# A change to a kernel

A Trainium2 kernel in Tile for eight cores. Each change is traced through the code before it is run; then its result is given, and at the end why.

## The inputs

From the reference program:

~~~python
kernel_name = 'mk_xattn_seq_d1_seqx_r8_c16d22'
~~~

The reference program's inputs, by name, type and shape, before any split over the cores:

~~~text
x: bfloat16 [128, 64, 128]
ctx_1024: bfloat16 [128, 64, 128]
mask_BxS2_ff1: bfloat16 [128, 64]
L0_xattn_w_q: bfloat16 [128, 1024]
L0_xattn_w_k: bfloat16 [128, 1024]
L0_xattn_w_v: bfloat16 [128, 1024]
L0_xattn_w_r: bfloat16 [128, 1024]
L0_xattn_mlp_w: bfloat16 [1024, 128]
L0_xattn_u1: bfloat16 [1, 16, 1, 64]
L0_xattn_u2: bfloat16 [1, 16, 1, 64]
L0_xattn_R: bfloat16 [128, 128]
L0_xattn_ln_gamma: bfloat16 [128]
L0_xattn_ln_beta: bfloat16 [128]
~~~

## The kernel

This version passes the check below.

~~~python
from concourse import mybir, bass
F32 = mybir.dt.float32
BF = mybir.dt.bfloat16
ALU = mybir.AluOpType
ACTF = mybir.ActivationFunctionType
AX = mybir.AxisListType
def input_shard_spec():
    return {"ctx_1024": (None, ("core_a", "core_b", "hbm"), None)}
def kernel(tc, ins, outs):
    nc = tc.nc
    out = outs[0]
    x = ins["x"]
    ctx = ins["ctx_1024"]
    maskin = ins["mask_BxS2_ff1"]
    R = ins["L0_xattn_R"]
    u1 = ins["L0_xattn_u1"]
    u2 = ins["L0_xattn_u2"]
    pid = nc.sync.partition_id()
    with (
        tc.tile_pool(name="const", bufs=1) as cp,
        tc.tile_pool(name="stage", bufs=1) as stg,
        tc.tile_pool(name="kv", bufs=2) as kvp,
        tc.tile_pool(name="work", bufs=2) as wk,
        tc.tile_pool(name="psS", bufs=2, space=bass.MemoryType.PSUM) as psS,
        tc.tile_pool(name="psM", bufs=4, space=bass.MemoryType.PSUM) as psM,
    ):
        xq = cp.tile([128, 8, 128], BF, name="xq")
        cx = cp.tile([128, 8, 128], BF, name="cx")
        xk = cp.tile([128, 8, 128], BF, name="xk")
        wq = cp.tile([128, 1024], BF, name="wq")
        wkk = cp.tile([128, 1024], BF, name="wkk")
        wv = cp.tile([128, 1024], BF, name="wv")
        wr = cp.tile([128, 1024], BF, name="wr")
        rr = cp.tile([16, 128], BF, name="rr")
        ur = cp.tile([4, 64], BF, name="ur")
        mw = cp.tile([128, 16, 128], BF, name="mw")
        msk = cp.tile([128, 64], BF, name="msk")
        gb = cp.tile([128, 2, 128], BF, name="gb")
        xr = cp.tile([128, 2, 4, 128], BF, name="xr")
        nc.sync.dma_start(out=cx[:], in_=ctx[:, :, :])
        nc.scalar.dma_start(out=wkk[:], in_=ins["L0_xattn_w_k"][:, :])
        nc.scalar.dma_start(out=wq[:], in_=ins["L0_xattn_w_q"][:, :])
        nc.scalar.dma_start(out=wr[:], in_=ins["L0_xattn_w_r"][:, :])
        nc.sync.dma_start(out=xq[:, 0:4, :], in_=x[:, bass.ds(pid * 4, 4), :])
        for hh in range(2):
            nc.sync.dma_start(out=rr[8 * hh:8 * hh + 8, :], in_=R[bass.ds(pid * 8 + 64 * hh, 8), :])
        for k, u in enumerate((u1, u2)):
            for hh in range(2):
                nc.sync.dma_start(out=ur[2 * k + hh:2 * k + hh + 1, :], in_=u[0, bass.ds(pid + 8 * hh, 1), 0, :])
        nc.scalar.dma_start(out=wv[:], in_=ins["L0_xattn_w_v"][:, :])
        nc.sync.dma_start(out=xq[:, 4:8, :], in_=x[:, bass.ds(pid * 4 + 32, 4), :])
        nc.sync.dma_start(out=xk[:], in_=x[:, bass.ds(pid * 8, 8), :])
        def late_loads():
            nc.sync.dma_start(out=msk[:], in_=maskin[:, :])
            for half in range(2):
                nc.sync.dma_start(out=mw[64 * half:64 * half + 64], in_=ins["L0_xattn_mlp_w"].rearrange("(c d) m -> d c m", d=64))
            nc.sync.dma_start(out=gb[:, 0, :], in_=ins["L0_xattn_ln_gamma"][None, :].to_broadcast([128, 128]))
            nc.sync.dma_start(out=gb[:, 1, :], in_=ins["L0_xattn_ln_beta"][None, :].to_broadcast([128, 128]))
            for hh in range(2):
                for g in range(4):
                    nc.sync.dma_start(out=xr[:, hh, g, :], in_=x[32 * g:32 * g + 32, bass.ds(pid * 4 + 32 * hh, 4), :])
        idn = cp.tile([128, 128], BF, name="idn")
        nc.gpsimd.memset(idn[:], 0.0)
        nc.gpsimd.affine_select(out=idn[:], in_=idn[:], pattern=[[-1, 128]], base=0, channel_multiplier=1,
                                compare_op=ALU.not_equal, fill=1.0)
        prm = cp.tile([128, 128], BF, name="prm")
        for t in range(2):
            nc.vector.tensor_copy(
                prm[:, 64 * t:64 * t + 64].rearrange("p (r b s) -> p r s b", r=2, s=2),
                idn[:].rearrange("p (r s t b) -> p t r s b", r=2, s=2, t=2)[:, t])
        pac = cp.tile([128, 128], BF, name="pac")
        nc.vector.tensor_copy(pac[:].rearrange("p (t c a) -> p t a c", t=2, a=4),
                              idn[:].rearrange("p (t a c) -> p t a c", t=2, a=4))
        wrm = cp.tile([128, 512], BF, name="wrm")
        nc.vector.memset(wrm[:], 0.0)
        ones = cp.tile([64, 128], F32, name="ones")
        nc.vector.memset(ones[:], -0.125 / 64.0)
        RW = cp.tile([128, 2, 192], BF, name="RW")
        nc.vector.memset(RW[:], 0.0)
        vts = [kvp.tile([128, 64, 160], BF, name="vt") for _ in range(2)]
        for vt in vts:
            nc.gpsimd.memset(vt[:, :, 15:16], 1.0)
            nc.gpsimd.memset(vt[:, :, 95:96], 1.0)
        def warm(n):
            pw = psM.tile([128, 512], F32, name="m")
            for _ in range(n):
                nc.tensor.matmul(pw[:], idn[:], wrm[:], start=True, stop=True)
        def transpose(src, t0, n, name):
            dst = cp.tile([128, n, 128], BF, name=name)
            pt = psM.tile([128, 1024], BF, name="m")
            for t in range(n):
                nc.tensor.transpose(pt[:, t * 128:(t + 1) * 128], src[:, t0 + t, :], prm[:])
            nc.vector.tensor_copy(dst[:].rearrange("p t b -> p (t b)"), pt[:, 0:n * 128])
            return dst
        uf = cp.tile([128, 4], F32, name="uf")
        du = cp.tile([128, 2], F32, name="du")
        nb = cp.tile([128, 2], F32, name="nb")
        def u_cols():
            pt = psM.tile([128, 512], F32, name="m")
            for half in range(2):
                nc.tensor.matmul(pt[64 * half:64 * half + 64, 0:4], ur[:], idn[0:4, 0:4], start=True, stop=True)
            nc.vector.tensor_copy(uf[:], pt[:, 0:4])
            nc.vector.tensor_tensor(du[:], uf[:, 2:4], uf[:, 0:2], ALU.subtract)
        def r_proj():
            rT = cp.tile([128, 16], BF, name="rT")
            pt = psM.tile([128, 1024], BF, name="m")
            nc.tensor.transpose(pt[:, 0:16], rr[:], idn[0:16, 0:16])
            nc.vector.tensor_copy(rT[:], pt[:, 0:16])
            pr = psM.tile([128, 512], F32, name="m")
            for c in range(16):
                for half in range(2):
                    nc.tensor.matmul(pr[64 * half:64 * half + 64, c * 16:(c + 1) * 16], wr[:, c * 64:(c + 1) * 64], rT[:],
                                     start=True, stop=True)
            for hh in range(2):
                nc.vector.tensor_copy(
                    RW[:, hh, 0:128].rearrange("p (t c) -> p t c", c=16),
                    pr[:, 0:256].rearrange("p (c h t) -> p h t c", c=16, h=2)[:, hh])
        def center(hh, q2):
            pc = psS.tile([128, 2, 512], F32, name="S")
            pcv = pc[0:64].rearrange("p k (n j) -> p (k n) j", n=4)
            for n in range(8):
                i = 8 * n + 3
                nc.tensor.matmul(pcv[:, n, :], q2[0:64, i, :], RW[0:64, hh, 63 - i:191 - i], start=True, stop=True)
            c8 = wk.tile([64, 8], F32, name="c8")
            cw = wk.tile([64, 2], F32, name="cw")
            nc.vector.tensor_reduce(c8[:], pcv, axis=AX.X, op=ALU.max)
            nc.vector.tensor_reduce(cw[:, 0:1], c8[:], axis=AX.X, op=ALU.max)
            nc.vector.tensor_reduce(cw[:, 1:2], c8[:], axis=AX.X, op=ALU.min)
            nc.vector.tensor_scalar(cw[:, 1:2], cw[:, 1:2], 0.22, None, op0=ALU.mult)
            nc.vector.scalar_tensor_tensor(cw[:, 0:1], cw[:, 0:1], 0.78, cw[:, 1:2], op0=ALU.mult, op1=ALU.add)
            pb = psM.tile([128, 512], F32, name="m")
            nc.tensor.matmul(pb[:, 0:1], ones[:], cw[:, 0:1], start=True, stop=True)
            nc.vector.tensor_copy(nb[:, hh:hh + 1], pb[:, 0:1])
        mT = cp.tile([128, 64], F32, name="mT")
        def mask_t():
            mp = cp.tile([128, 2, 64], BF, name="mp")
            for k in range(2):
                nc.vector.tensor_copy(mp[:, k], msk[:])
            pt = psM.tile([128, 1024], BF, name="m")
            nc.tensor.transpose(pt[:, 0:128], mp[:].rearrange("p k i -> p (k i)"), prm[:])
            nc.vector.tensor_copy(mT[0:64, :], pt[0:64, 0:64])
            nc.vector.tensor_copy(mT[64:128, :], pt[64:128, 64:128])
        load = {"a": 0.0, "d": 0.0}
        def evac(dst, src):
            if load["d"] + 0.598 < load["a"] + 0.478:
                load["d"] += 0.598
                nc.vector.tensor_copy(dst, src)
            else:
                load["a"] += 0.478
                nc.scalar.activation(dst, src, ACTF.Copy)
        def q_units(hh, xT, t0, q1, q2):
            def unit(c2):
                p = psM.tile([128, 512], F32, name="m")
                for k in range(2):
                    c = c2 * 2 + k
                    for bset in range(2):
                        nc.tensor.matmul(p[64 * bset:64 * bset + 64, k * 256:(k + 1) * 256], wq[:, c * 64:(c + 1) * 64],
                                         xT[:, t0:t0 + 4, 64 * bset:64 * bset + 64], start=True, stop=True)
                qa = q1[:].rearrange("p (a c) b -> p c a b", c=16)[:, 2 * c2:2 * c2 + 2]
                qb = q2[:].rearrange("p (a c) b -> p c a b", c=16)[:, 2 * c2:2 * c2 + 2]
                load["a"] += 0.571
                load["d"] += 0.2
                nc.scalar.activation(qa, p[:].rearrange("p (c a b) -> p c a b", c=2, a=4), ACTF.Identity,
                                     bias=uf[:, hh:hh + 1])
                for k in range(2):
                    nc.vector.tensor_scalar(qb[:, k], qa[:, k], du[:, hh:hh + 1], None, op0=ALU.add)
            return [lambda c2=c2: unit(c2) for c2 in range(8)]
        def kv_units(w, hT, dst):
            def unit(c):
                p = psM.tile([128, 512], F32, name="m")
                for bset in range(2):
                    nc.tensor.matmul(p[64 * bset:64 * bset + 64, :], w[:, c * 64:(c + 1) * 64],
                                     hT[:, :, 64 * bset:64 * bset + 64], start=True, stop=True)
                evac(dst[:].rearrange("p b (t c) -> p c t b", c=16)[:, c], p[:].rearrange("p (t b) -> p t b", b=64))
            return [lambda c=c: unit(c) for c in range(16)]
        def v_turn(vs, vt):
            vv = vt[:].rearrange("p b (s e) -> p s b e", s=2)
            for bset in range(2):
                nc.sync.dma_start_transpose(vv[:, bset, :, 16:80], vs[64 * bset:64 * bset + 64].rearrange("p b j -> p (b j)"))
        def scores(hh, g, ih, q1, q2, kt, P, fill):
            S = psS.tile([128, 2, 16, 32], F32, name="S")
            for il in range(32):
                i = ih * 32 + il
                for bset in range(2):
                    nc.tensor.matmul(S[:, bset, :, il], RW[64 * bset:64 * bset + 64, hh, 63 - i:191 - i],
                                     q2[64 * bset:64 * bset + 64, i, g * 16:(g + 1) * 16],
                                     start=(il == 0), stop=False, skip_group_check=True)
            fill(0)
            for b in range(16):
                for bset in range(2):
                    nc.tensor.matmul(S[:, bset, b, :], kt[64 * bset:64 * bset + 64, g * 16 + b, :],
                                     q1[64 * bset:64 * bset + 64, ih * 32:(ih + 1) * 32, g * 16 + b],
                                     start=False, stop=(b == 15), skip_group_check=True)
            load["a"] += 1.0
            nc.scalar.activation(P[:, :, :, ih * 32:(ih + 1) * 32], S[:], ACTF.Exp, bias=nb[:, hh:hh + 1], scale=0.125)
            fill(1)
        def causal(P):
            pm = P[64:128].rearrange("p s b i -> p (s b) i")
            nc.gpsimd.affine_select(out=pm, in_=pm, pattern=[[0, 32], [1, 64]], base=0,
                                    channel_multiplier=-1, compare_op=ALU.is_ge, fill=0.0)
        recs = cp.tile([128, 2, 64], F32, name="recs")
        recm = cp.tile([128, 2, 64], F32, name="recm")
        def pv(hh, b0, n, Ps, vt, att):
            O = psM.tile([128, 7, 65], F32, name="m")
            for k in range(n):
                b = b0 + k
                P = Ps[b // 16]
                for bset in range(2):
                    nc.tensor.matmul(O[64 * bset:64 * bset + 64, k, :], P[:, bset, b % 16, :],
                                     vt[:, b, 80 * bset + 15:80 * bset + 80], start=True, stop=True)
            load["d"] += 0.7
            rs = recs[:, hh, b0:b0 + n]
            rm = recm[:, hh, b0:b0 + n]
            nc.vector.reciprocal(rs, O[:, 0:n, 0])
            nc.vector.tensor_tensor(rm, rs, mT[:, b0:b0 + n], ALU.mult)
            nc.vector.tensor_tensor(att[:, b0:b0 + n, :], O[:, 0:n, 1:65], rm[:, :, None].to_broadcast([128, n, 64]), ALU.mult)
        Z = cp.tile([128, 8, 128], BF, name="Z")
        def out_round(hh, rd, att):
            AT = wk.tile([128, 16, 2, 16, 4], BF, name="AT")
            ga = att[:, rd * 32:(rd + 1) * 32, :].rearrange("p (b s) d -> p b (s d)", s=2)
            pa = psS.tile([128, 2, 1024], BF, name="S")
            for k in range(16):
                nc.tensor.transpose(pa[:, k // 8, (k % 8) * 128:(k % 8 + 1) * 128], ga[:, k], pac[:])
            for h2 in range(2):
                nc.vector.tensor_copy(AT[:, :, :, h2 * 8:(h2 + 1) * 8, :],
                                      pa[:, h2].rearrange("p (b t c a) -> p c t b a", b=8, t=2, c=16))
            pq = psS.tile([128, 2, 512], F32, name="S")
            for c in range(16):
                for s in range(2):
                    st = AT[64 * s:64 * s + 64, c].rearrange("p t b a -> p (t b a)")
                    nc.tensor.matmul(pq[:, s, 0:128], st, mw[64 * s:64 * s + 64, c, :],
                                     start=(c == 0), stop=(c == 15))
            y = wk.tile([128, 2, 128], F32, name="y")
            st6 = wk.tile([128, 2, 6], F32, name="st6")
            mv = wk.tile([128, 2, 2], F32, name="mv")
            nc.vector.tensor_tensor(y[:], pq[:, :, 0:128], xr[:, hh, rd * 2:rd * 2 + 2, :], ALU.add)
            for s in range(2):
                nc.vector.bn_stats(st6[:, s], y[:, s])
            for s in range(2):
                nc.vector.bn_aggr(mv[:, s], st6[:, s])
            rstd = rsqrt(mv[:, :, 1])
            for s in range(2):
                nc.vector.tensor_scalar(y[:, s], y[:, s], mv[:, s, 0:1], rstd[:, s:s + 1], op0=ALU.subtract, op1=ALU.mult)
            nc.gpsimd.tensor_tensor(y[:], y[:], gb[:, 0:1, :].to_broadcast([128, 2, 128]), ALU.mult)
            nc.gpsimd.tensor_tensor(Z[:, hh * 4 + rd * 2:hh * 4 + rd * 2 + 2, :], y[:],
                                    gb[:, 1:2, :].to_broadcast([128, 2, 128]), ALU.add)
            send(hh, rd)
        def rsqrt(var):
            v = wk.tile([128, 2], F32, name="rv")
            r0 = wk.tile([128, 2], F32, name="r0")
            t0 = wk.tile([128, 2], F32, name="t0")
            nc.vector.tensor_scalar(v[:], var, 1e-5, None, op0=ALU.add)
            I32 = mybir.dt.int32
            nc.vector.tensor_scalar(t0[:].bitcast(I32), v[:].bitcast(I32), 1, None, op0=ALU.logical_shift_right)
            nc.vector.tensor_scalar(r0[:].bitcast(I32), t0[:].bitcast(I32), -1.0, float(0x5f3759df), op0=ALU.mult, op1=ALU.add)
            for k in range(2):
                nc.vector.tensor_tensor(t0[:], r0[:], r0[:], ALU.mult)
                nc.vector.scalar_tensor_tensor(t0[:], t0[:], -0.5, v[:], op0=ALU.mult, op1=ALU.mult)
                nc.vector.scalar_tensor_tensor(r0[:], t0[:], 1.5, r0[:], op0=ALU.add, op1=ALU.mult)
            return r0
        EVD = nc.dram_tensor("evd", [2, 128, 8, 4, 128], BF)
        def send(hh, rd):
            ev = EVD[hh]
            with tc.collective(replica_groups=[list(range(8))], shared_outs=[ev[64 * rd:64 * rd + 64]], sems=1) as cc:
                (recv,) = cc.sems
                inc = 0
                for s in range(2):
                    inc += cc.remote_dma_broadcast_einops(ev[64 * rd + 32 * s:64 * rd + 32 * s + 32], Z[:, hh * 4 + rd * 2 + s, :],
                                                   remote_sem=recv, repeat="R (b a) m -> S b R a m", sizes={"a": 4})
                cc.wait_inc(recv, inc, acquire=[ev[64 * rd:64 * rd + 64]])
            nc.sync.dma_start(out=out[64 * rd:64 * rd + 64, 32 * hh:32 * hh + 32, :],
                              in_=ev[64 * rd:64 * rd + 64].rearrange("b r a m -> b (r a) m"))
        fills = []
        def fill(n):
            def f(_):
                for _ in range(min(n, len(fills))):
                    fills.pop(0)()
            return f
        hd = []
        for hh in range(2):
            hd.append(dict(
                q1=kvp.tile([128, 64, 64], BF, name="q1"), q2=kvp.tile([128, 64, 64], BF, name="q2"),
                kt=kvp.tile([128, 64, 128], BF, name="kt"), vt=vts[hh],
                att=wk.tile([128, 64, 64], BF, name="att"), P={}))
        def group_scores(hh, g, n):
            d = hd[hh]
            P = wk.tile([128, 2, 16, 64], BF, name="P", bufs=3)
            d["P"][g] = P
            for ih in range(2):
                scores(hh, g, ih, d["q1"], d["q2"], d["kt"], P, fill(n))
            causal(P)
        def group_pv(hh, g):
            d = hd[hh]
            b0 = 16 * g
            for n in (6, 5, 5):
                pv(hh, b0, n, d["P"], d["vt"], d["att"])
                b0 += n
        vss = [stg.tile([128, 64, 128], BF, name="vs") for _ in range(2)]
        def chunks(l, n):
            for f in l[:n]:
                f()
            del l[:n]
        def slot(hh, s, after):
            g, ih = s // 2, s % 2
            d = hd[hh]
            if ih == 0:
                d["P"][g] = wk.tile([128, 2, 16, 64], BF, name="P", bufs=3)
            scores(hh, g, ih, d["q1"], d["q2"], d["kt"], d["P"][g], lambda _: None)
            if ih == 1:
                causal(d["P"][g])
            for f in after:
                f()
        def run():
            warm(14)
            cxT = transpose(cx, 0, 8, "cxT")
            ku = kv_units(wkk, cxT, hd[0]["kt"])
            chunks(ku, 8)
            xqT = transpose(xq, 0, 4, "xqT")
            u_cols()
            chunks(q_units(0, xqT, 0, hd[0]["q1"], hd[0]["q2"]), 8)
            r_proj()
            center(0, hd[0]["q2"])
            chunks(ku, 8)
            late_loads()
            v0 = kv_units(wv, cxT, vss[0])
            slot(0, 0, [])
            chunks(v0, 7)
            slot(0, 1, [])
            chunks(v0, 9)
            v_turn(vss[0], vts[0])
            slot(0, 2, [])
            xqT1 = transpose(xq, 4, 4, "xqT1")
            xkT = transpose(xk, 0, 8, "xkT")
            q1 = q_units(1, xqT1, 0, hd[1]["q1"], hd[1]["q2"])
            k1 = kv_units(wkk, xkT, hd[1]["kt"])
            v1 = kv_units(wv, xkT, vss[1])
            chunks(v1, 2)
            mask_t()
            slot(0, 3, [])
            chunks(v1, 7)
            slot(0, 4, [])
            chunks(v1, 7)
            v_turn(vss[1], vts[1])
            group_pv(0, 0)
            slot(0, 5, [])
            chunks(q1, 6)
            group_pv(0, 1)
            slot(0, 6, [])
            chunks(q1, 2)
            center(1, hd[1]["q2"])
            chunks(k1, 5)
            out_round(0, 0, hd[0]["att"])
            slot(0, 7, [])
            group_pv(0, 2)
            chunks(k1, 11)
            slot(1, 0, [])
            group_pv(0, 3)
            slot(1, 1, [])
            out_round(0, 1, hd[0]["att"])
            slot(1, 2, [])
            slot(1, 3, [])
            group_pv(1, 0)
            slot(1, 4, [])
            slot(1, 5, [])
            group_pv(1, 1)
            slot(1, 6, [])
            out_round(1, 0, hd[1]["att"])
            slot(1, 7, [])
            group_pv(1, 2)
            group_pv(1, 3)
            out_round(1, 1, hd[1]["att"])
        with tc.manual_schedule(engines={mybir.EngineType.PE}):
            run()
~~~

## The check

Each version is built for the chip and then run in the instruction-level simulator with its race detector on. The run must end, and the outputs must be finite and agree with the reference within bounds. A version can fail by a data race, a semaphore race, a deadlock, NaN or inf, wrong values, a read of memory that it has not written, or a refusal by the build. The simulator fills memory that was never written with NaN and refuses most reads of bytes that still belong to an earlier tile. Tile gives a tile its slot at its first write; tiles of one tag take their slots in the order in which the code first writes them, while other ready work may be reordered; a deadlock over slots is found when the kernel is built.

## Change 1, to the kernel above

~~~diff
--- before.py
+++ after.py
@@ -18,7 +18,7 @@
     pid = nc.sync.partition_id()
     with (
         tc.tile_pool(name="const", bufs=1) as cp,
-        tc.tile_pool(name="stage", bufs=1) as stg,
+        tc.tile_pool(name="stage", bufs=2) as stg,
         tc.tile_pool(name="kv", bufs=2) as kvp,
         tc.tile_pool(name="work", bufs=2) as wk,
         tc.tile_pool(name="psS", bufs=2, space=bass.MemoryType.PSUM) as psS,
@@ -34,7 +34,7 @@
         rr = cp.tile([16, 128], BF, name="rr")
         ur = cp.tile([4, 64], BF, name="ur")
         mw = cp.tile([128, 16, 128], BF, name="mw")
-        msk = cp.tile([128, 64], BF, name="msk")
+        mp = cp.tile([128, 2, 64], BF, name="mp")
         gb = cp.tile([128, 2, 128], BF, name="gb")
         xr = cp.tile([128, 2, 4, 128], BF, name="xr")
         nc.sync.dma_start(out=cx[:], in_=ctx[:, :, :])
@@ -51,7 +51,8 @@
         nc.sync.dma_start(out=xq[:, 4:8, :], in_=x[:, bass.ds(pid * 4 + 32, 4), :])
         nc.sync.dma_start(out=xk[:], in_=x[:, bass.ds(pid * 8, 8), :])
         def late_loads():
-            nc.sync.dma_start(out=msk[:], in_=maskin[:, :])
+            for k in range(2):
+                nc.sync.dma_start(out=mp[:, k], in_=maskin[:, :])
             for half in range(2):
                 nc.sync.dma_start(out=mw[64 * half:64 * half + 64], in_=ins["L0_xattn_mlp_w"].rearrange("(c d) m -> d c m", d=64))
             nc.sync.dma_start(out=gb[:, 0, :], in_=ins["L0_xattn_ln_gamma"][None, :].to_broadcast([128, 128]))
@@ -128,14 +129,13 @@
             nc.vector.tensor_reduce(cw[:, 1:2], c8[:], axis=AX.X, op=ALU.min)
             nc.vector.tensor_scalar(cw[:, 1:2], cw[:, 1:2], 0.22, None, op0=ALU.mult)
             nc.vector.scalar_tensor_tensor(cw[:, 0:1], cw[:, 0:1], 0.78, cw[:, 1:2], op0=ALU.mult, op1=ALU.add)
+            return cw
+        def center_b(hh, cw):
             pb = psM.tile([128, 512], F32, name="m")
             nc.tensor.matmul(pb[:, 0:1], ones[:], cw[:, 0:1], start=True, stop=True)
             nc.vector.tensor_copy(nb[:, hh:hh + 1], pb[:, 0:1])
         mT = cp.tile([128, 64], F32, name="mT")
         def mask_t():
-            mp = cp.tile([128, 2, 64], BF, name="mp")
-            for k in range(2):
-                nc.vector.tensor_copy(mp[:, k], msk[:])
             pt = psM.tile([128, 1024], BF, name="m")
             nc.tensor.transpose(pt[:, 0:128], mp[:].rearrange("p k i -> p (k i)"), prm[:])
             nc.vector.tensor_copy(mT[0:64, :], pt[0:64, 0:64])
@@ -177,7 +177,7 @@
             vv = vt[:].rearrange("p b (s e) -> p s b e", s=2)
             for bset in range(2):
                 nc.sync.dma_start_transpose(vv[:, bset, :, 16:80], vs[64 * bset:64 * bset + 64].rearrange("p b j -> p (b j)"))
-        def scores(hh, g, ih, q1, q2, kt, P, fill):
+        def scores(hh, g, ih, q1, q2, kt, P, mid=None):
             S = psS.tile([128, 2, 16, 32], F32, name="S")
             for il in range(32):
                 i = ih * 32 + il
@@ -185,7 +185,8 @@
                     nc.tensor.matmul(S[:, bset, :, il], RW[64 * bset:64 * bset + 64, hh, 63 - i:191 - i],
                                      q2[64 * bset:64 * bset + 64, i, g * 16:(g + 1) * 16],
                                      start=(il == 0), stop=False, skip_group_check=True)
-            fill(0)
+            if mid:
+                mid()
             for b in range(16):
                 for bset in range(2):
                     nc.tensor.matmul(S[:, bset, b, :], kt[64 * bset:64 * bset + 64, g * 16 + b, :],
@@ -193,7 +194,6 @@
                                      start=False, stop=(b == 15), skip_group_check=True)
             load["a"] += 1.0
             nc.scalar.activation(P[:, :, :, ih * 32:(ih + 1) * 32], S[:], ACTF.Exp, bias=nb[:, hh:hh + 1], scale=0.125)
-            fill(1)
         def causal(P):
             pm = P[64:128].rearrange("p s b i -> p (s b) i")
             nc.gpsimd.affine_select(out=pm, in_=pm, pattern=[[0, 32], [1, 64]], base=0,
@@ -215,26 +215,31 @@
             nc.vector.tensor_tensor(rm, rs, mT[:, b0:b0 + n], ALU.mult)
             nc.vector.tensor_tensor(att[:, b0:b0 + n, :], O[:, 0:n, 1:65], rm[:, :, None].to_broadcast([128, n, 64]), ALU.mult)
         Z = cp.tile([128, 8, 128], BF, name="Z")
-        def out_round(hh, rd, att):
+        def round_t(hh, rd):
             AT = wk.tile([128, 16, 2, 16, 4], BF, name="AT")
-            ga = att[:, rd * 32:(rd + 1) * 32, :].rearrange("p (b s) d -> p b (s d)", s=2)
-            pa = psS.tile([128, 2, 1024], BF, name="S")
-            for k in range(16):
-                nc.tensor.transpose(pa[:, k // 8, (k % 8) * 128:(k % 8 + 1) * 128], ga[:, k], pac[:])
+            ga = hd[hh]["att"][:, rd * 32:(rd + 1) * 32, :].rearrange("p (b s) d -> p b (s d)", s=2)
             for h2 in range(2):
+                pa = psM.tile([128, 1024], BF, name="m")
+                for k in range(8):
+                    nc.tensor.transpose(pa[:, k * 128:(k + 1) * 128], ga[:, h2 * 8 + k], pac[:])
+                load["d"] += 0.6
                 nc.vector.tensor_copy(AT[:, :, :, h2 * 8:(h2 + 1) * 8, :],
-                                      pa[:, h2].rearrange("p (b t c a) -> p c t b a", b=8, t=2, c=16))
-            pq = psS.tile([128, 2, 512], F32, name="S")
+                                      pa[:].rearrange("p (b t c a) -> p c t b a", b=8, t=2, c=16))
+            hd[hh]["AT"] = AT
+        def round_p(hh, rd):
+            AT = hd[hh]["AT"]
+            pq = [psM.tile([128, 512], F32, name="m") for _ in range(2)]
             for c in range(16):
                 for s in range(2):
                     st = AT[64 * s:64 * s + 64, c].rearrange("p t b a -> p (t b a)")
-                    nc.tensor.matmul(pq[:, s, 0:128], st, mw[64 * s:64 * s + 64, c, :],
+                    nc.tensor.matmul(pq[s][:, 0:128], st, mw[64 * s:64 * s + 64, c, :],
                                      start=(c == 0), stop=(c == 15))
+            load["d"] += 2.0
             y = wk.tile([128, 2, 128], F32, name="y")
             st6 = wk.tile([128, 2, 6], F32, name="st6")
             mv = wk.tile([128, 2, 2], F32, name="mv")
-            nc.vector.tensor_tensor(y[:], pq[:, :, 0:128], xr[:, hh, rd * 2:rd * 2 + 2, :], ALU.add)
             for s in range(2):
+                nc.vector.tensor_tensor(y[:, s], pq[s][:, 0:128], xr[:, hh, rd * 2 + s, :], ALU.add)
                 nc.vector.bn_stats(st6[:, s], y[:, s])
             for s in range(2):
                 nc.vector.bn_aggr(mv[:, s], st6[:, s])
@@ -259,9 +264,16 @@
                 nc.vector.scalar_tensor_tensor(r0[:], t0[:], 1.5, r0[:], op0=ALU.add, op1=ALU.mult)
             return r0
         EVD = nc.dram_tensor("evd", [2, 128, 8, 4, 128], BF)
+        scr = cp.tile([128, 2], BF, name="scr")
+        sends = []
         def send(hh, rd):
             ev = EVD[hh]
-            with tc.collective(replica_groups=[list(range(8))], shared_outs=[ev[64 * rd:64 * rd + 64]], sems=1) as cc:
+            so = [ev[64 * rd:64 * rd + 64]]
+            if not sends:
+                nc.gpsimd.tensor_copy(scr[:], vts[1][:, 63, 79:160:80])
+                so.append(scr[:])
+            sends.append(1)
+            with tc.collective(replica_groups=[list(range(8))], shared_outs=so, sems=1) as cc:
                 (recv,) = cc.sems
                 inc = 0
                 for s in range(2):
@@ -300,16 +312,14 @@
             for f in l[:n]:
                 f()
             del l[:n]
-        def slot(hh, s, after):
+        def slot(hh, s, mid=None):
             g, ih = s // 2, s % 2
             d = hd[hh]
             if ih == 0:
                 d["P"][g] = wk.tile([128, 2, 16, 64], BF, name="P", bufs=3)
-            scores(hh, g, ih, d["q1"], d["q2"], d["kt"], d["P"][g], lambda _: None)
+            scores(hh, g, ih, d["q1"], d["q2"], d["kt"], d["P"][g], mid)
             if ih == 1:
                 causal(d["P"][g])
-            for f in after:
-                f()
         def run():
             warm(14)
             cxT = transpose(cx, 0, 8, "cxT")
@@ -319,55 +329,60 @@
             u_cols()
             chunks(q_units(0, xqT, 0, hd[0]["q1"], hd[0]["q2"]), 8)
             r_proj()
-            center(0, hd[0]["q2"])
+            cw = center(0, hd[0]["q2"])
             chunks(ku, 8)
             late_loads()
             v0 = kv_units(wv, cxT, vss[0])
-            slot(0, 0, [])
+            slot(0, 0, lambda: center_b(0, cw))
             chunks(v0, 7)
-            slot(0, 1, [])
+            slot(0, 1)
             chunks(v0, 9)
             v_turn(vss[0], vts[0])
-            slot(0, 2, [])
+            xkT = transpose(xk, 0, 8, "xkT")
             xqT1 = transpose(xq, 4, 4, "xqT1")
-            xkT = transpose(xk, 0, 8, "xkT")
             q1 = q_units(1, xqT1, 0, hd[1]["q1"], hd[1]["q2"])
             k1 = kv_units(wkk, xkT, hd[1]["kt"])
             v1 = kv_units(wv, xkT, vss[1])
-            chunks(v1, 2)
+            slot(0, 2)
             mask_t()
-            slot(0, 3, [])
             chunks(v1, 7)
-            slot(0, 4, [])
-            chunks(v1, 7)
+            slot(0, 3)
+            chunks(v1, 9)
             v_turn(vss[1], vts[1])
+            slot(0, 4)
             group_pv(0, 0)
-            slot(0, 5, [])
-            chunks(q1, 6)
+            chunks(q1, 4)
+            slot(0, 5)
             group_pv(0, 1)
-            slot(0, 6, [])
-            chunks(q1, 2)
-            center(1, hd[1]["q2"])
+            chunks(q1, 4)
+            slot(0, 6)
+            cw1 = center(1, hd[1]["q2"])
+            chunks(k1, 6)
+            slot(0, 7)
+            round_t(0, 0)
+            group_pv(0, 2)
+            center_b(1, cw1)
             chunks(k1, 5)
-            out_round(0, 0, hd[0]["att"])
-            slot(0, 7, [])
-            group_pv(0, 2)
-            chunks(k1, 11)
-            slot(1, 0, [])
+            round_p(0, 0)
+            chunks(k1, 5)
+            slot(1, 0)
             group_pv(0, 3)
-            slot(1, 1, [])
-            out_round(0, 1, hd[0]["att"])
-            slot(1, 2, [])
-            slot(1, 3, [])
+            slot(1, 1)
+            round_t(0, 1)
+            slot(1, 2)
+            round_p(0, 1)
+            slot(1, 3)
             group_pv(1, 0)
-            slot(1, 4, [])
-            slot(1, 5, [])
+            slot(1, 4)
+            slot(1, 5)
             group_pv(1, 1)
-            slot(1, 6, [])
-            out_round(1, 0, hd[1]["att"])
-            slot(1, 7, [])
+            slot(1, 6)
+            round_t(1, 0)
+            slot(1, 7)
             group_pv(1, 2)
+            round_p(1, 0)
             group_pv(1, 3)
-            out_round(1, 1, hd[1]["att"])
+            round_t(1, 1)
+            round_p(1, 1)
         with tc.manual_schedule(engines={mybir.EngineType.PE}):
             run()
~~~

### Trace

1. The hunks in order:
   - `stage` goes from 1 to 2 slots of tag `vs`.
   - `msk` goes; `mp` `[128,2,64]` moves to the top and is filled by two DMAs.
   - `center` splits, returning `cw`; `center_b` has the `ones` matmul (tag `m`) and writes `nb`.
   - `mask_t` loses its two copies.
   - `scores` gets `mid` between its two matmul loops and loses its fill calls.
   - `out_round` becomes `round_t` (two `m` tiles, `AT`) and `round_p` (two `m` tiles, `y`, `send`).
   - `send` gains a GpSimd copy into `scr` `[128,2]`, and `scr[:]` joins `shared_outs` once.
   - `slot` takes `mid`; `run` is reordered.

2. PSUM. Tag `S` is 2 × 4 KiB, or 4 banks; tag `m` is 4 × 2 KiB, or 4 banks. All 8 are used, as before. `pa` is now 1024 bf16 = 2048 bytes, one bank. `pq[s]` is 512 fp32 = 2048 bytes, one bank.

3. Do the `pq` matmuls from different row halves share a bank? `AT[64 * s:64 * s + 64, c]` puts s=0 on rows 0–63 and s=1 on rows 64–127. Each writes its own `pq[s]`, and two live tiles never share a bank. Each bank has one `start` at c=0 and one `stop` at c=15. No clear reaches the other group.

4. Can the four `m` slots lock? PE keeps code order. In `round_p`, `pq[0]` and `pq[1]` are first written at c=0, with no other `m` allocation until c=15. Earlier `m` tiles are freed by ACT or DVE evacuations that need no later PE work. In `round_t`, each `pa` is freed by its `AT` copy. No cycle forms.

5. Does `mid` disturb the open accumulation in `S`? For slot (0,0), 64 `RW` matmuls are followed by `center_b`, which writes column 0 of a separate `m` bank. The flags of `S` are untouched. `cw` depends only on the earlier `pc` tile, whose `S` slot DVE frees. The Exp that reads `nb[:, 0:1]` is traced after `mid`, so the dependency is recorded. For hh=1, `center_b(1, cw1)` comes before `slot(1, 0)`.

6. Order of `run`:
   - `v1` runs 7+9=16, `q1` 4+4=8, `k1` 6+5+5=16.
   - All of `q1` precedes `center(1, ...)`, and all of `k1` precedes `slot(1, 0)`.
   - `xkT` and `xqT1` are written before their units.
   - `mT` is written by `mask_t()` before `group_pv(0, 0)`.
   - `mp` is written by `late_loads` for k=0 and k=1 before the transpose.

   Each read has its writer first.

7. `P` has 3 slots. Head 0 groups 0, 1, 2 are written by slot 4. Group 3 at slot 6 needs group 0, freed by `group_pv(0, 0)`. Slot (1,0) needs (0,1), (1,2) needs (0,2), (1,4) needs (0,3), and (1,6) needs (1,0); each `group_pv` already stands earlier. `AT` has 2 slots, and each `round_p` precedes the next `round_t`. `att` rows 0–31 need groups 0 and 1, and 32–63 need 2 and 3; all are earlier.

8. Shapes. `pa` splits 8·2·16·4 = 1024 into `AT[:, :, :, h2*8:(h2+1)*8, :]`, which is 16·2·8·4 = 1024. The add takes `[128,128]` from `y[:, s]`, `pq[s]` and `xr[:, hh, rd*2+s, :]`, with one PSUM input. These are legal for VectorE.

9. `scr` copies `vts[1][:, 63, 79:160:80]`, elements 79 and 159. `vv[:, bset, :, 16:80]` ends at 79 for s=0 and 80+79=159 for s=1, so both transposes wrote them. The operand is SBUF, legal for GpSimd. The copy holds back the first collective until those transposes land, which suits the Trainium skill's debugging-hangs page: transposes in flight with remote writes can hang DMA. How the builder treats an SBUF entry in `shared_outs` is not printed.

10. Does the second `vs` slot fit? One `vs` is 64·128·2 = 16384 bytes, so the pool doubles to 32768. The sum per partition, with small tiles rounded up to 32 bytes:
    - const: `xq`, `cx`, `xk` 6144; four weights 8192; `rr` 256; `ur` 128; `mw` 4096; `mp` 256; `gb` 512; `xr` 2048: 21632.
    - const continued: `idn`, `prm`, `pac` 768; `wrm` 1024; `ones` 512; `RW` 768; `cxT`, `xqT`, `xqT1`, `xkT` 6144: 30848.
    - const end: `uf`, `du`, `nb`, `rT` 128; `mT` 256; `recs`, `recm` 1024; `Z` 2048; `scr` 32: 34336.
    - stage 32768.
    - kv: `vt` 2·20480 = 40960; `q1` 16384; `q2` 16384; `kt` 32768: 106496.
    - work: `c8` 64; `cw` 64; `att` 16384; `P` 12288; `AT` 8192; `y` 2048; `st6` 128; `mv` 64; `rv`, `r0`, `t0` 192: 39424.

    Total: 34336 + 32768 + 106496 + 39424 = 213024 bytes.

11. The Trainium skill's SBUF page gives 224 KiB less a 16 KiB descriptor scratch, about 208 KiB = 212992 bytes. The total is 32 bytes over. Without `scr` it would be exactly 212992, so the four-byte `scr`, rounded to 32, takes it past. Before the change the sum was 196736 bytes, well inside.

12. Is the rounding decisive? Without it the saving is 92 bytes in const (`uf` 16, `du` 24, `nb` 24, `scr` 28) and 256 in work (`cw` 48, `st6` 32, `mv` 32, `rv`/`r0`/`t0` 144), giving 212676, which would fit by 316. Tile pads SBUF tiles to 32 bytes per partition, so 213024 stands. The skill's figure is marked approximate, and that is the remaining doubt.

13. Weighing. The dataflow, slot order and PSUM banks close in steps 2 to 9. The one finding is space: the pools ask for 213024 bytes against 212992. A refusal comes at build, before any schedule matters, so it would be met first. The forecast is a refusal for lack of SBUF, by a margin thin enough that a slightly larger real limit would let the kernel pass.

Verdict before the run: the build refuses it (chance of passing: 45 in 100).

### Result

The version was refused by the build.

~~~text
ValueError: Not enough space for pool "work" with 38.5 kb per partition, max_allocated=0 in MemoryType.SB. There was 38.3125 kb per partition left
Pool allocated at kernel.py:30
~~~

## Trying a fix

Steps 10 and 11 found this: "work" asks 38.5 kb, their 39424 bytes; 38.3125 kb, 39232, is left. The shortage is 192 bytes, not 32. `stage` with `bufs=2` set it off. Multiplying in place within `recs` makes `recm` unnecessary, returning 512 bytes and keeping both `vs` slots.

~~~diff
--- before.py
+++ after.py
@@ -200,5 +200,4 @@
                                     channel_multiplier=-1, compare_op=ALU.is_ge, fill=0.0)
         recs = cp.tile([128, 2, 64], F32, name="recs")
-        recm = cp.tile([128, 2, 64], F32, name="recm")
         def pv(hh, b0, n, Ps, vt, att):
             O = psM.tile([128, 7, 65], F32, name="m")
@@ -211,5 +210,5 @@
             load["d"] += 0.7
             rs = recs[:, hh, b0:b0 + n]
-            rm = recm[:, hh, b0:b0 + n]
+            rm = rs
             nc.vector.reciprocal(rs, O[:, 0:n, 0])
             nc.vector.tensor_tensor(rm, rs, mT[:, b0:b0 + n], ALU.mult)
~~~

Removing `recm` frees 512 bytes of "const", so "work" should find 39744 bytes for its 39424, with 320 to spare. `rs` is read elsewhere only as the multiply's input, so overwriting it element by element keeps the values; `y` is already updated in place. Slot counts stay. The remaining risk is a fault that the refusal hid, chiefly how `scr[:]` in `shared_outs` is treated, or the new PE order. Chance of passing: 83 in 100.

The patched version passed the check.

The pass confirms that room was the fault and that 512 bytes suffice; the patched version was not run on a chip. The patch cures the fault for the check and keeps both `vs` slots, `scr` and the new order. It gives up only a separate copy of the reciprocals, which nothing read after the multiply. Narrowing `wrm` and its warm-up matmul output together, by at least 96 columns, is another place; no run tested it.

## Why change 1 failed

The rule is the one that the build applied: a pool must fit in what the pools before it have left of the partition. The Trainium skill's SBUF page gives only about 208 KiB as usable. The message and the printed tiles put the room at 212832 bytes, 160 below 212992; nothing printed shows where the difference goes. Before the change, `bufs=1` on `stage` protected these lines, with a printed total of 196736 bytes.

On a chip. The build refuses this version, so no program exists and nothing reaches a chip.

The trace in hindsight. The forecast was right, and steps 10 and 11 decided it. Step 10's `work` sum is exactly the size that the build names, which also settles the padding doubt: unpadded it would be 39168.

Step 11, "32 bytes over": the shortage was 192. Step 11 also says that `scr` "takes it past": without it the pools would still be 160 over, so the second `vs` slot is the cause. Step 12, "would fit by 316": the room for the printed tiles is 173600 + 39232 = 212832, which makes it 156. Step 13 repeats "against 212992", and its doubt about a larger real limit closes the other way.

Step 9 left the treatment of `scr[:]` in `shared_outs` open. The patched version keeps that line and passed, so the build accepts it; the pass does not show that the entry is needed.

To carry over. When a change adds a slot or a tile to an SBUF pool, add up every pool per partition with tile padding. The 208 KiB is approximate, so a total within a few hundred bytes of it is settled only by the build: here 213024 bytes were refused and the patched 212512 were accepted.
